# A change to a kernel

A Trainium2 kernel in raw Bass. Each change is traced through the code before it is run; then its result is given, and at the end why.

## The inputs

From the reference program:

~~~python
kernel_name = 'mk_seq_preln_d2_jaxref_r8_cf7c97'
~~~

The reference program's inputs, by name, type and shape:

~~~text
L0_attn_hidden_states: float32 [1, 1024, 512]
L0_attn_in_proj_w: float32 [10304, 512]
L0_attn_conv_weight: float32 [6144, 4]
L0_attn_conv_bias: float32 [6144]
L0_attn_dt_bias: float32 [64]
L0_attn_A_log: float32 [64]
L0_attn_D: float32 [64]
L0_attn_norm_weight: float32 [4096]
L0_attn_out_proj_w: float32 [512, 4096]
L0_ffn_gate_qweight: int32 [64, 1376]
L0_ffn_gate_scales: float32 [4, 1376]
L0_ffn_gate_qzeros: int32 [4, 172]
L0_ffn_gate_g_idx: int32 [512]
L0_ffn_up_qweight: int32 [64, 1376]
L0_ffn_up_scales: float32 [4, 1376]
L0_ffn_up_qzeros: int32 [4, 172]
L0_ffn_up_g_idx: int32 [512]
L0_ffn_down_qweight: int32 [172, 512]
L0_ffn_down_scales: float32 [10, 512]
L0_ffn_down_qzeros: int32 [10, 64]
L0_ffn_down_g_idx: int32 [1376]
L1_attn_Wq: float32 [512, 16, 32]
L1_attn_bq: float32 [16, 32]
L1_attn_Wk: float32 [512, 16, 8]
L1_attn_bk: float32 [16, 8]
L1_attn_Wv: float32 [512, 16, 8]
L1_attn_bv: float32 [16, 8]
L1_ffn_W_base: float32 [512, 512]
L1_ffn_b_base: float32 [512]
L1_ffn_W_router: float32 [8, 512]
L1_ffn_A: float32 [8, 16, 512]
L1_ffn_B: float32 [8, 512, 16]
~~~

## The kernel

This version passes the check below. Parts that the changes do not touch are left out, as marked.

~~~python
from contextlib import ExitStack
import math
import numpy as np
import concourse.bass as bass
from concourse import mybir
F32 = mybir.dt.float32
F32R = mybir.dt.float32r
BF16 = mybir.dt.bfloat16
I32 = mybir.dt.int32
U32 = mybir.dt.uint32
ALU = mybir.AluOpType
ACT = mybir.ActivationFunctionType
AX = mybir.AxisListType
P = 128
L = 1024
D = 512
KT = D // P
HALF = L // 2
NC = L // P
CH = NC // 2
H = 64
HD = 64
G = 8
HG = H // G
GW = HG * HD
NS = 128
TAPS = 4
TILES = GW // P + 2
TB, TC = TILES - 2, TILES - 1
WT = TILES + KT + GW // P
RAW = 4
# ... lines 32 to 40 stand in the diff
GU = D // GRP
GD = INTER // GRP
NI = NT * P
PACK = 8
# ... lines 45 to 51 left out
def wait(eng, sem, count):
    if isinstance(count, int) and count <= 0:
        return
    eng.wait_ge(sem, count)
def at(eng, value):
    return value if isinstance(value, int) else eng.snap(value)
def three_pass(pe, out, lhs, rhs, k_tiles, lo_ready=None, start=True):
# ... lines 59 to 64 left out
        last = pe.matmul(out, lhs(k)[1], rhs(k)[0], start=False, stop=(k == k_tiles - 1))
    return last
def mixer(nc, io, ctx, up, x_res, ident, xn_hi, xn_lo, mean_var2, rstd2, q_prep):
    def sb(name, shape, dt=F32):
        return ctx.enter_context(nc.sbuf_tensor(name, shape, dt))
    def pb(name):
        return ctx.enter_context(nc.psum_tensor(name, [P, 512], F32))
    def sem(name):
        return ctx.enter_context(nc.semaphore(name))
# ... lines 74 to 76 left out
    conv = sb("conv", [P, 2, HALF])
    gate_first = sb("gate_first", [P, KT, HALF])
    sb("spare", [P, (UP_BYTES - (nc.sbuf_base - start)) // 4])
    wr_hi, wr_lo = sb("wr_hi", [P, WT - TILES, 512], F32R), sb("wr_lo", [P, WT - TILES, 512], F32R)
    conv_w = sb("conv_taps", [P, G, TILES, TAPS + 1])
    norm_w = sb("norm_scale", [P, G, GW // P])
    halo = sb("halo", [P, TILES, TAPS - 1])
    q_buf = sb("q_buf", [P, 6, GRP])
# ... lines 85 to 98 stand in the diff
    y = sb("y", [P, GW])
    zt_hi = sb("zt_hi", [P, GW // P, P], F32R)
    zt_lo = sb("zt_lo", [P, GW // P, P], F32R)
    squares = sb("squares", [P, GW])
    state = sb("state", [P, GW])
    state_dec = sb("state_dec", [P, GW])
# ... lines 105 to 110 stand in the diff
    d_b = sb("d_cols", [P, G * (GW // P)])
    ones = sb("ones_col", [P, 1])
    head_c = sb("head_consts", [P, 4])
# ... lines 114 to 119 left out
    xnt = em[:, :, 0:D]
    gate = (gate_first, gate_second)
    w_dt = e_cum
# ... lines 123 to 129 stand in the diff
    s_raw = [sem(f"s_raw{i}") for i in range(RAW)]
# ... lines 131 to 147 stand in the diff
    s_xdt, s_xw, s_xd, s_std, s_txd, s_rs, s_wlo, s_sum = (
        sem(f"pool_{k}") for k in ("xdt", "xw", "xd", "std", "txd", "rs", "wlo", "sum"))
    MADE_IN = [(0, 1), (2, 3), (4,), (5,)]
# ... lines 151 to 161 left out
    def rows_in(last, c):
        return ROWS_IN.get(c, ()) if last else ()
# ... lines 164 to 176 left out
    LAST = NC * G - 1
# ... lines 178 to 203 left out
    def conv_tiles(g, last, c):
        def made(c):
# ... lines 206 to 216 left out
    def by_tile(ap):
        return ap.rearrange("p (j t) -> p j t", j=GW // P)
    def by_col(ap):
        return ap.unsqueeze(2).broadcast_to([P, GW // P, P])
    DT, DTW, ETOT = range(3)
    def by_head(ap):
        return ap.rearrange("p (h d) -> p h d", h=HG)
    def by_half(a):
        return a[:].rearrange("p (a c) h -> p a c h", a=2)
    def transposed(p):
        return p[:].rearrange("p (c a h) -> p a c h", c=CH, a=2)
# ... lines 228 to 234 stand in the diff
               for k in range(PART)]
    q_zero1 = q_buf[:, 3, GRP // 2:GRP // 2 + (NSC + NSD) // 2].bitcast(BF16)
    q_zero = q_buf[:, 4, 0:NSC + NSD].bitcast(I32)
# ... lines 238 to 240 left out
    def sync(sp):
        for c in range(NC):
            sp.dma_start(x_res[:, c, :], io["x"][c * P:(c + 1) * P, :]).then_inc(s_x[c], 16)
            if c == 0:
                sp.dma_start(ident[:], io["ident"]).then_inc(s_ident, 16)
            if c == 3:
                sp.dma_start(head_c[:, 0:2], io["head_c"]).then_inc(s_const, 16)
                sp.dma_start(w_dt[:], io["w_dt"]).then_inc(s_const, 16)
        sp.dma_start(conv_w[:], io["conv_w"]).then_inc(s_const, 16)
# ... lines 250 to 259 stand in the diff
            if is_zero(g) and w >= TILES + KT:
                before = w - 2 * RAW
# ... lines 262 to 299 stand in the diff
                if last and c == 0:
                    for dst, k in ((q_raw, "q_scales"), (q_zero, "q_zeros"), (q_index, "q_index"), (q_shift, "z_shift")):
                        sp.dma_start(dst, io[k]).then_inc(s_q_in, 16)
# ... lines 303 to 317 left out
        def tables():
            sp.wait_ge(s_q_out, 16 * (2 * PART + 4))
            sp.wait_ge(s_prj, 2 * G * TILES)
            sp.wait_ge(s_xc, 2 * G * TILES)
            sp.wait_ge(s_z, (G - 1) * NC + CH)
            for w in (WT - 1, TILES - 1):
                sp.wait_ge(*lo_count(G - 1, w))
# ... lines 325 to 335 left out
    def gpsimd(pool):
# ... lines 337 to 347 left out
        def group(g, last):
            for c in range(NC):
                n = g * NC + c
                st = g * (NC - 1) + c
# ... lines 352 to 380 left out
                if c > 0:
                    pool.wait_ge(s_t, st)
                    pool.wait_ge(s_xd, n + 1)
                    pool.tensor_tensor(y[:], y[:], x_d[:], ALU.add).then_inc(s_txd, 1)
                if last and c >= CH:
                    norm(n - 1, (c - 1) % 2)
                if last and c == CH + 1:
                    pool.wait_ge(s_z, (G - 1) * NC + CH)
# ... lines 389 to 391 left out
        def sum_squares(m):
            pool.wait_ge(s_sq, m + 1)
# ... lines 394 to 400 left out
        def norm(m, slot):
            pool.wait_ge(s_v, m + 1)
            pool.tensor_tensor(g_rstd[:, slot:slot + 1], ssv[:, slot:slot + 1], m_half[:], ALU.pow).then_inc(s_rs, 1)
        def w_rest(g, w):
            pool.wait_ge(s_whi, hi_count(g, w))
            pool.tensor_tensor(lo_of(w), raw_of(g, w), hi_of(w).bitcast(F32), ALU.subtract)\
# ... lines 407 to 409 left out
        pool.wait_ge(ln_rs, 1)
        for c in range(NC):
            pool.wait_ge(ln_var, 2 * (c + 1))
# ... lines 413 to 419 stand in the diff
        group(G - 1, True)
        sum_squares(LAST)
        up.rest(pool, 0, 0, 0)
        norm(LAST, (NC - 1) % 2)
        up.rest(pool, 0, 1, 1)
        rstd_of(NC - 1)
    def scalar(act):
        def w_round(g, w):
            raw_ready(act, g, w)
            if w < TILES + KT:
                act.activation(hi_of(w), raw_of(g, w), ACT.Copy).then_inc(s_whi, 1)
            else:
                k = w - TILES - KT
                act.activation(hi_of(w), w_raw[:, w % RAW, :], ACT.Copy, scale=norm_w[:, bass.ds(g, 1), k])\
                    .then_inc(s_whi, 1)
        def tile_in(T, g, j, bank=None):
            p = bank_of(j) if bank is None else bank
            act.wait_ge(s_prj, T + 1)
            wait(act, s_xc, T - 1)
            act.activation(conv[:, j % 2, :], p[:], ACT.Identity, bias=conv_w[:, bass.ds(g, 1), j, TAPS],
                           scale=conv_w[:, bass.ds(g, 1), j, TAPS - 1]).then_inc(s_cin, 1)
        def tile_silu(T, g, j, hf):
            act.wait_ge(s_tap, tapped(g, hf, j) + TAPPED[hf])
            act.activation(xbc[:, j, half_cols(hf)], conv[:, j % 2, :], ACT.Silu).then_inc(s_xc, 1)
        def z_round(m, p):
            act.wait_ge(s_z, m + 1)
            wait(act, s_out, m)
            act.activation(zt_hi[:].rearrange("p k t -> p (k t)"), p[:], ACT.Copy).then_inc(s_zhi, 1)
        def row_norm(k):
            act.wait_ge(l2_rs, k + 1)
            wait(act, l2_tr, k - 1)
            act.wait_ge(s_tap, tapped(G - 1, 1, TILES - 1) + TAPPED[1])
            act.activation(up.rows[:, k % 2, :], x_res[:, k, :], ACT.Identity, bias=mean_var2[:, k, 0:1])\
                .then_inc(l2_xn, 1)
            act.wait_ge(l2_xn, 2 * k + 1)
            act.activation(up.rows[:, k % 2, :], up.rows[:, k % 2, :], ACT.Copy, scale=rstd2[:, k:k + 1])\
# ... lines 456 to 460 left out
        def gate_silu(T, j, hf, p=p_gate):
            act.wait_ge(s_gate, T + 1)
            act.activation(gate[hf][:, j, :], p[:], ACT.Silu).then_inc(s_sg, 1)
        def group(g, last):
            for c in range(NC):
                n = g * NC + c
                left, now, later = conv_tiles(g, last, c)
                splits = () if last else SPLIT_IN.get(c, ())
# ... lines 469 to 482 stand in the diff
                    w_round(g + 1, w)
                if c % CH == 0:
                    wait(act, s_xd, n)
                if c == 0:
                    wait(act, s_out, n)
# ... lines 488 to 491 left out
                for k in rows_in(last, c):
                    row_norm(k)
                for k in rows_in(last, c):
                    row_round(k)
                for T, tg, j, _ in later:
                    tile_in(T, tg, j)
                made = gate_tile(g, last, c)
                if c == 0:
                    gate_silu(CH + n, made[1], made[2], gate_bank(c))
                act.wait_ge(s_y, n + 1)
                wait(act, s_ss, n)
                act.activation(squares[:], y[:], ACT.Square).then_inc(s_sq, 1)
                if made and 0 < c % CH < 2 or made and c == CH:
                    gate_silu(CH + n, made[1], made[2], gate_bank(c))
                z_round(n, y_bank(last, c))
                if made and c % CH >= 2:
                    gate_silu(CH + n, made[1], made[2], gate_bank(c))
        for c in range(NC):
            act.wait_ge(ln_tr, c + 1)
            act.activation(xn_hi[:, :, c * P:(c + 1) * P], (p_x, p_in)[c % 2][:].rearrange("p (k t) -> p k t", k=KT),
# ... lines 512 to 517 left out
        act.wait_ge(dt_ve, 4)
        act.activation(t_e, t_v, ACT.Abs).then_inc(dt_ac, 1)
        act.wait_ge(dt_ac, 1)
        act.activation(t_e, t_e, ACT.Exp, scale=-1.0).then_inc(dt_ac, 1)
        act.activation(head_c[:, 3:4], head_c[:, 1:2], ACT.Exp).then_inc(dt_ac, 1)
        act.wait_ge(dt_ve, 5)
        act.activation(t_r, t_w, ACT.Ln).then_inc(dt_ac, 1)
        act.wait_ge(dt_ac, 4)
        act.activation(t_rem, t_r, ACT.Exp, scale=-1.0).then_inc(dt_ac, 1)
        tile_in(0, 0, 0, p_tile)
# ... lines 528 to 536 stand in the diff
                gate_silu(2, 2, 0, p_x)
# ... lines 538 to 543 stand in the diff
        group(G - 1, True)
        row_norm(NC - 2)
        up.round_w(act, 0, 0, 0)
# ... lines 547 to 549 left out
    def vector(ve):
        def tile_taps(T, g, j, hf, steps, bank=None):
            p = bank_of(j) if bank is None else bank
            s = j % 2
            base = tapped(g, hf, j)
            for k in steps:
                if k == 0:
                    ve.wait_ge(s_cin, T + 1)
                wait(ve, s_tap, base + k)
                if k < TAPS - 1:
                    tap = TAPS - 2 - k
                    sh = TAPS - 1 - tap
                    ve.scalar_tensor_tensor(out=conv[:, s, sh:], in0=p[:, 0:HALF - sh],
                                            scalar=conv_w[:, bass.ds(g, 1), j, tap],
                                            in1=conv[:, s, sh:], op0=ALU.mult, op1=ALU.add).then_inc(s_tap, 1)
                elif hf == 0:
                    ve.tensor_copy(halo[:, j, :], p[:, HALF - TAPS + 1:]).then_inc(s_tap, 1)
                else:
                    tap = k - TAPS + 1
                    sh = TAPS - 1 - tap
                    ve.scalar_tensor_tensor(out=conv[:, s, 0:sh], in0=halo[:, j, tap:],
                                            scalar=conv_w[:, bass.ds(g, 1), j, tap],
                                            in1=conv[:, s, 0:sh], op0=ALU.mult, op1=ALU.add).then_inc(s_tap, 1)
        def variance(m, slot, ss):
            ve.wait_ge(s_ss, m + 1)
            wait(ve, s_rs, m - 1)
            ve.tensor_scalar(ssv[:, slot:slot + 1], ss, 1.0 / GW, EPS, ALU.mult, ALU.add)\
                .then_inc(s_v, 1)
        def z_rest(m, p):
            ve.wait_ge(s_zhi, m + 1)
            ve.tensor_tensor(zt_lo[:].rearrange("p k t -> p (k t)"), p[:],
                             zt_hi[:].rearrange("p k t -> p (k t)").bitcast(F32), ALU.subtract).then_inc(s_zlo, 1)
        def residual(m, c, p):
            ve.wait_ge(s_out, m + 1)
# ... lines 584 to 608 left out
        def row_rest(k):
            ve.wait_ge(l2_hi, k + 1)
            ve.tensor_tensor(xn_lo[:, :, k * P:(k + 1) * P], p_row[k][:].rearrange("p (k t) -> p k t", k=KT),
                             xn_hi[:, :, k * P:(k + 1) * P].bitcast(F32), ALU.subtract).then_inc(l2_lo, 1)
# ... lines 613 to 632 left out
        def group(g, last):
# ... lines 634 to 637 left out
            ve.tensor_scalar(d_g[:], d_b[:, bass.ds(g * (GW // P), GW // P)], 1.0, None, ALU.mult).then_inc(s_head, 1)
            for c in range(NC):
                n = g * NC + c
                st = g * (NC - 1) + c
                first = isinstance(g, int) and n == 0
                left, now, later = conv_tiles(g, last, c)
                tail = last and c >= CH
                ve.wait_ge(s_gb, n + 1)
                wait(ve, s_m, 2 * n)
                ve.tensor_tensor(gm, p_gb[:, 0:P], tri[:], ALU.mult).then_inc(s_gm, 1)
                ve.tensor_copy(b_tok[:], p_gb[:, P:2 * P]).then_inc(s_gm, 1)
                for tile in left:
# ... lines 650 to 658 stand in the diff
                if not first and not tail:
                    variance(n - 1, (c - 1) % 2, ss_bank(last, c))
                if c > 0:
# ... lines 662 to 667 stand in the diff
                    wait(ve, s_stu, st)
                    if c > 0:
                        ve.wait_ge(s_std, g * (NC - 2) + c)
                        ve.tensor_tensor(state[:], p_x[:], state_dec[:], ALU.add).then_inc(s_stu, 1)
                    else:
                        wait(ve, s_inter, st)
# ... lines 674 to 686 left out
                ve.wait_ge(s_intra, n + 1)
                if c > 0:
                    ve.wait_ge(s_txd, st)
                    ve.tensor_tensor(y[:], y[:], p[:], ALU.add).then_inc(s_y, 1)
                else:
                    ve.wait_ge(s_xd, n + 1)
                    wait(ve, s_sq, n)
                    wait(ve, s_z, n)
                    ve.tensor_tensor(y[:], x_d[:], p[:], ALU.add).then_inc(s_y, 1)
                ve.wait_ge(s_y, n + 1)
                ve.wait_ge(s_sg, g * NC + (CH if c < CH else NC))
# ... lines 698 to 718 left out
        for c in range(NC + 3):
# ... lines 720 to 737 left out
            if c == CH + 1:
                ve.tensor_copy(hi_of(WT - 1), w_dt[:]).then_inc(dt_ve, 1)
                ve.memset(t_mask, 1.0).then_inc(dt_ve, 1)
                ve.wait_ge(dt_ve, 2)
                ve.tensor_tensor(lo_of(WT - 1), w_dt[:], hi_of(WT - 1).bitcast(F32), ALU.subtract)\
                    .then_inc(s_split_dt, 1)
                ve.memset(t_mask[:, 0:HALF:P], 0.0).then_inc(s_split_dt, 1)
        for a in range(2):
            rows = slice(a * H, (a + 1) * H)
            ve.wait_ge(dt_mm, a + 1)
            ve.tensor_scalar(t_v[rows], (p_d0, p_d1)[a][rows, :], head_c[rows, 0:1], None, ALU.add)\
                .then_inc(dt_ve, 1)
        ve.wait_ge(dt_ac, 2)
        ve.tensor_scalar(t_w, t_e, 1.0, None, ALU.add).then_inc(dt_ve, 1)
        ve.wait_ge(dt_ve, 5)
        ve.tensor_scalar(t_dt, t_w, -1.0, None, ALU.add).then_inc(dt_ve, 1)
        ve.tensor_scalar(t_v, t_v, 0.0, None, ALU.max).then_inc(dt_ve, 1)
        ve.wait_ge(dt_ve, 7)
        ve.tensor_tensor(t_dt, t_e, t_dt, ALU.subtract).then_inc(dt_ve, 1)
        ve.wait_ge(dt_ve, 8)
        ve.wait_ge(dt_ac, 5)
        ve.tensor_tensor(t_dt, t_dt, t_rem, ALU.mult).then_inc(s_split_dt, 1)
        ve.wait_ge(s_split_dt, 3)
        ve.tensor_tensor(t_dt, t_dt, t_r, ALU.add).then_inc(dt_ve, 1)
        ve.tensor_scalar(head_c[:, 2:3], head_c[:, 3:4], -1.0, None, ALU.mult).then_inc(dt_ve, 1)
        ve.wait_ge(dt_ve, 10)
        ve.tensor_tensor(t_dt, t_dt, t_v, ALU.add).then_inc(ln_st, 1)
        ve.wait_ge(ln_st, NC + 1)
        ve.tensor_scalar(t_a, t_dt, head_c[:, 2:3], LOG_FLOOR, ALU.mult, ALU.max).then_inc(ln_st, 1)
        ve.wait_ge(ln_st, NC + 2)
        ve.wait_ge(s_split_dt, 2)
        ve.tensor_tensor_scan(t_cum, t_mask, t_a, 0.0, ALU.mult, ALU.add).then_inc(ln_st, 1)
        ve.wait_ge(ln_st, NC + 3)
# ... lines 771 to 792 stand in the diff
        group(G - 1, True)
        up.scale(ve, 0, 0, 0)
        variance(LAST, (NC - 1) % 2, ss_bank(True, NC))
        up.scale(ve, 0, 1, 1)
        row_rest(NC - 2)
        up.hot_down(ve)
        residual(LAST, NC - 1, p_y)
# ... lines 800 to 802 left out
    def tensor(pe):
        def conv_tile(T, g, j, hf, bank=None, made=0):
            if bank is not None:
                wait(pe, s_tap, TAPS * (j - 1))
            elif j in (1, 2, 4):
                wait(pe, s_sg, made)
            else:
                wait(pe, s_tap, tapped(g, hf, {3: 2}.get(j, j)))
            if hf == 0:
                pe.wait_ge(s_whi, hi_count(g, j))
                pe.wait_ge(*lo_count(g, j))
            three_pass(pe, (bank_of(j) if bank is None else bank)[:],
                       lambda k: (k_part(hi_of(j), k), k_part(lo_of(j), k)),
                       lambda k: (xn_hi[:, k, half_cols(hf)], xn_lo[:, k, half_cols(hf)]), KT).then_inc(s_prj, 1)
        def gate_product(g, j, hf, p=p_gate):
            if hf == 0:
                pe.wait_ge(s_whi, hi_count(g, TILES + j))
                pe.wait_ge(*lo_count(g, TILES + j))
            three_pass(pe, p[:], lambda k: (k_part(hi_of(TILES + j), k), k_part(lo_of(TILES + j), k)),
                       lambda k: (xn_hi[:, k, half_cols(hf)], xn_lo[:, k, half_cols(hf)]), KT).then_inc(s_gate, 1)
        def next_gate(g, last, n, c):
            tile = gate_tile(g, last, c)
            if tile:
# ... lines 826 to 828 left out
                elif c % CH == 2:
                    pe.wait_ge(s_tap, tapped(tg, hf, 4))
                else:
                    pe.wait_ge(s_sg, CH + n)
                gate_product(*tile, gate_bank(c))
        def sum_rows(m, ss):
            pe.wait_ge(s_sum, 2 * (m + 1))
            pe.matmul(ss, squares[:, 0:P], ones[:], start=True, stop=True).then_inc(s_ss, 1)
        def row_transpose(k, n):
# ... lines 838 to 844 stand in the diff
                wait(pe, l2_lo, {3: 2, 4: 4, 5: 5}.get(k, 0))
            for j in range(KT):
                mm = pe.transpose(k_part(p_row[k][:], j), up.rows[:, k % 2, j * P:(j + 1) * P], ident[:])
            mm.then_inc(l2_tr, 1)
        def out_product(m, p):
            wait(pe, s_res, m)
            pe.wait_ge(s_zhi, m + 1)
            three_pass(pe, p[:], lambda k: (zt_hi[:, k, :], zt_lo[:, k, :]),
                       lambda k: (hi_of(TILES + KT + k), lo_of(TILES + KT + k)), GW // P,
                       lambda: pe.wait_ge(s_zlo, m + 1)).then_inc(s_out, 1)
        def group(g, last):
            for c in range(NC):
                n = g * NC + c
                first = isinstance(g, int) and n == 0
                tail = last and c >= CH
                left, now, later = conv_tiles(g, last, c)
                cs = slice(c * P, (c + 1) * P)
                if c % CH == 0:
                    pe.wait_ge(s_xc, (2 * g + c // CH + 1) * TILES - 2)
                if c > 0:
                    pe.wait_ge(s_stu, g * (NC - 1) + c)
                elif first:
                    pe.wait_ge(s_sg, CH - 1)
                else:
                    pe.wait_ge(s_xs, n)
                for j in range(GW // P):
                    mm = pe.transpose(p_x[:, j * P:(j + 1) * P], xbc[:, j, cs], ident[:])
                mm.then_inc(s_xt, 1)
                wait(pe, s_m, 2 * n)
                if tail:
                    pe.wait_ge(s_v, n - 1)
                if c % CH == 0:
# ... lines 877 to 912 stand in the diff
                    mm.then_inc(s_inter, 1)
                if c < NC - 1:
                    pe.wait_ge(s_gm, 2 * (n + 1))
                    pe.wait_ge(s_xw, g * (NC - 1) + c + 1)
                    pe.wait_ge(s_xs, n + 1)
                    pe.matmul(p_x[:], b_tok[:], x_w[:], start=True, stop=True).then_inc(s_stn, 1)
# ... lines 919 to 925 stand in the diff
                for k in rows_in(last, c):
                    row_transpose(k, n)
                pe.wait_ge(s_m, 2 * (n + 1))
                pe.wait_ge(s_xdt, n + 1)
                if last and c == NC - 1:
                    pe.wait_ge(s_xs, n + 1)
                else:
                    wait(pe, s_zlo, n)
                for h in range(HG):
                    a, j = h % 2 * HD, h // 2
                    mm = pe.matmul(y_bank(last, c)[a:a + HD, j * P:(j + 1) * P], x_dt[:, h * HD:(h + 1) * HD],
                                   em[:, c % 2, h * P:(h + 1) * P], start=True, stop=True)
                mm.then_inc(s_intra, 1)
                next_gate(g, last, n, c)
        pe.wait_ge(s_ident, 16)
        for c in range(NC):
            pe.wait_ge(ln_xn, c + 1)
            wait(pe, ln_lo, c - 1)
            for k in range(KT):
                mm = pe.transpose((p_x, p_in)[c % 2][:, k * P:(k + 1) * P], xnt[:, c % 2, k * P:(k + 1) * P], ident[:])
            mm.then_inc(ln_tr, 1)
        pe.wait_ge(s_split_dt, 1)
        for a in range(2):
            pe.wait_ge(ln_lo, CH * (a + 1))
            three_pass(pe, (p_d0, p_d1)[a][:],
                       lambda k: (k_part(hi_of(WT - 1), k), k_part(lo_of(WT - 1), k)),
                       lambda k: (xn_hi[:, k, half_cols(a)], xn_lo[:, k, half_cols(a)]), KT).then_inc(dt_mm, 1)
        conv_tile(0, 0, 0, 0, p_tile)
        pe.wait_ge(dt_ve, 4)
        conv_tile(1, 0, 1, 0, p_d1)
# ... lines 956 to 978 stand in the diff
        pe.wait_ge(s_res, LAST)
        up.spread(pe, 0, 1, 1)
        sum_rows(LAST, ss_bank(True, NC))
        out_product(LAST, p_y)
        row_transpose(NC - 2, LAST)
        up.product(pe, 0, 0, 0)
        up.product(pe, 0, 1, 0)
        row_transpose(NC - 1, LAST)
        pe.wait_ge(l2_lo, NC - 1)
        up.spread_down(pe)
        pe.wait_ge(l2_lo, NC)
# ... lines 990 to 993 left out
def swiglu_up(nc, io, ctx, up, at_place, xn_hi, xn_lo, h_hi, h_ring, h_rows, h_put, wd_hi, wd_lo, q_prep, early):
    sb = at_place
    def sem(name):
        return ctx.enter_context(nc.semaphore(name))
# ... lines 998 to 1003 left out
    up.rows = h_lo[:].bitcast(F32)
# ... lines 1005 to 1016 left out
    f_zero = sem("f_zero")
    f_gu, f_d, f_shift, f_scales, f_scales_d, f_hot = (
        sem(f"f_{k}") for k in ("gu", "d", "shift", "scales", "scales_d", "hot"))
# ... lines 1020 to 1039 left out
    def load_q(sp, t, m):
        row = at(sp, (3 * t + m) * P)
# ... lines 1042 to 1062 left out
    def sync(sp):
        def put_h(t, hf):
            sp.wait_ge(s_hl[hf], (2 - hf) * (t + 1))
            row = at(sp, t * P)
# ... lines 1067 to 1073 left out
        for dst, src, s_in in early:
# ... lines 1075 to 1084 left out
    def zeros(pool):
        for a in (sc_d, zp_d, hot_d):
            pool.memset(a[:], 0.0).then_inc(f_zero, 1)
# ... lines 1088 to 1147 left out
    def scale(ve, t, m, slot):
# ... lines 1149 to 1190 left out
    def spread(pe, t, m, slot):
# ... lines 1192 to 1206 left out
        for k in range(KT):
            r = slice(m * D + k * P, m * D + (k + 1) * P)
            mm = pe.matmul(p_s[slot][:, k * P:(k + 1) * P], hot_gu[:, r], sc_gu[:, cols], start=True, stop=True)
# ... lines 1210 to 1239 left out
    up.tables, up.zeros, up.rest, up.round_w, up.unpack, up.scale = tables, zeros, rest, round_w, unpack, scale
# ... lines 1241 to 1256 left out
def token_tiles(nc, io, ctx, x_res, h_hi, h_ring, h_rows, h_put, wd_hi, wd_lo, ident, prod, wkv_raw, w_in):
    def sb(name, shape, dt=F32):
        return ctx.enter_context(nc.sbuf_tensor(name, shape, dt))
    def pb(name):
        return ctx.enter_context(nc.psum_tensor(name, [P, 512], F32))
    def sem(name):
        return ctx.enter_context(nc.semaphore(name))
# ... lines 1264 to 1276 left out
    rows = sb("rows23", [P, 2, D])
# ... lines 1278 to 1302 left out
    s_a, s_t2, s_t3, s_t4, s_b, s_r, s_c, s_dl = (
# ... lines 1304 to 1468 left out
        ve.scalar_tensor_tensor(out=b_two[:], in0=b_two[:].bitcast(F32), scalar=ident[0:2, 0:1], in1=b_rest,
                                op0=ALU.mult, op1=ALU.add).then_inc(w_bias, 1)
# ... lines 1471 to 1559 left out
    def _(pe):
        def down(i, k0, k1):
            hi, lo = h_hi[:, :, i * P:(i + 1) * P], h_ring[:, i % 2, :, :]
            for k in range(k0, k1):
                for n, (x, w) in enumerate(((hi, wd_hi), (hi, wd_lo), (lo, wd_hi))):
                    mm = pe.matmul(p_a[:], x[:, k, :], w[:, k, :], start=(k == 0 and n == 0),
# ... lines 1566 to 1573 left out
        def step(i):
# ... lines 1575 to 1577 left out
            if live(b):
                pe.wait_ge(a_rows2, b + 1)
                wait(pe, a_n2, 2 * b)
                for k in range(KT):
                    mm = pe.transpose(p_t2[:, k * P:(k + 1) * P], rows2[:, k * P:(k + 1) * P], ident[:])
# ... lines 1583 to 1600 left out
            if live(d):
                pe.wait_ge(a_hw, d + 1)
                for n, (x, w) in enumerate(((hw_hi, wl_hi), (hw_hi, wl_lo), (hw_lo, wl_hi))):
                    if n == 2:
                        pe.wait_ge(v_lo4, d + 1)
                    mm = pe.matmul(p_c[:], x[:], w[:], start=False, stop=(n == 2))
                mm.then_inc(s_dl, 1)
            if live(c):
                pe.wait_ge(v_n3, c + 1)
                wait(pe, v_lo3, c)
                for k in range(KT):
                    mm = pe.transpose(p_t3[:, k * P:(k + 1) * P], rows3[:, k * P:(k + 1) * P], ident[:])
                mm.then_inc(s_t3, 1)
            down_start(i + 1)
            if live(c):
# ... lines 1616 to 1625 left out
                for k in range(KT):
                    for n, (x, w) in enumerate(((n3_hi, wb_hi), (n3_hi, wb_lo), (n3_lo, wb_hi))):
                        mm = pe.matmul(p_c[:], x[:, k, :], w[:, k, :], start=False, stop=False)
# ... lines 1629 to 1632 left out
def program(nc, io):
    with ExitStack() as outer:
        def sb(ctx, name, shape, dt=F32):
            return ctx.enter_context(nc.sbuf_tensor(name, shape, dt))
        x_res = sb(outer, "x_res", [P, NC, D])
        ident = sb(outer, "identity", [P, P])
        mean_var = sb(outer, "mean_var2", [P, NC, 2])
        rstd = sb(outer, "rstd2", [P, NC])
        q_prep = {k: nc.dram_tensor(f"q_{k}", shape, dt, kind="Internal").ap() for k, shape, dt in (
            ("sc_gu", [PART, P, NSC], BF16), ("sc_d", [PART, P, NSD], BF16), ("zp_gu", [P, NSC], BF16),
            ("zp_d", [P, NSD], BF16), ("gi_gu", [P, NGI], F32), ("gi_d", [P, NGD], F32))}
# ... lines 1644 to 1696 left out
def layouts(v):
    f = {k: np.ascontiguousarray(np.asarray(a)) for k, a in v.items()}
    io = {"x": f["L0_attn_hidden_states"].reshape(L, D)}
    wi = f["L0_attn_in_proj_w"]
    inner = H * HD
    gate, x, b, c, dt = np.split(wi, np.cumsum([inner, inner, G * NS, G * NS]), axis=0)
# ... lines 1703 to 1708 left out
    ow = f["L0_attn_out_proj_w"].reshape(D, G, GW // P, P).transpose(1, 2, 3, 0)
    io["w"] = np.concatenate([cw, gw, ow], axis=1).reshape(G * WT, P, 512)
    dt2 = np.concatenate([dt, dt], axis=0)
    io["w_dt"] = dt2.reshape(P, KT, P).transpose(2, 1, 0).reshape(P, 512)
    kw = np.concatenate([f["L0_attn_conv_weight"], f["L0_attn_conv_bias"][:, None]], axis=1)
    io["conv_w"] = conv_rows(np.split(kw, [inner, inner + G * NS])).transpose(2, 0, 1, 3)
    io["norm_w"] = f["L0_attn_norm_weight"].reshape(G, GW // P, P).transpose(2, 0, 1)
    hc = np.stack([f["L0_attn_dt_bias"], f["L0_attn_A_log"]], axis=1)
    io["head_c"] = np.concatenate([hc, hc], axis=0)
# ... lines 1718 to 1740 stand in the diff
        return np.pad(a, w)
    gu = [np.repeat(pad(f[f"L0_ffn_{m}_qweight"], NI, 1), 8, axis=0).reshape(KT, P, NT, P).transpose(2, 1, 0, 3)
          .reshape(NT, P, 512) for m in ("gate", "up")]
    dn = np.repeat(pad(f["L0_ffn_down_qweight"], NI // 8, 0), 8, axis=0).reshape(NT, P, D)
    io["q"] = np.stack([gu[0], gu[1], dn], axis=1).reshape(3 * NT, P, 512)
    scales = [np.concatenate([pad(f[f"L0_ffn_{m}_scales"], NI, 1) for m in ("gate", "up")], axis=1),
              f["L0_ffn_down_scales"]]
    zeros = [np.concatenate([pad(f[f"L0_ffn_{m}_qzeros"], NI // 8, 1) for m in ("gate", "up")], axis=1),
# ... lines 1749 to 1774 left out
    io = {k: nc.dram_tensor(k, a.shape, mybir.dt.from_np(a.dtype), kind="ExternalInput").ap()
          for k, a in arrays.items()}
# ... lines 1777 to 1780 left out
~~~

## The check

Each version is built for the chip and then run in the instruction-level simulator with its race detector on. The run must end, and the outputs must be finite and agree with the reference within bounds. A version can fail by a data race, a semaphore race, a deadlock, NaN or inf, wrong values, a read of memory that it has not written, or a refusal by the build. The simulator fills memory that was never written with NaN and refuses most reads of bytes that still belong to an earlier tile.

## Change 1, to the kernel above

~~~diff
--- before.py
+++ after.py
@@ -32,9 +32,6 @@
 EPS = 1e-5
 LOG_FLOOR = -87.0
 PART = 3
-NTHR = 63
-KD = PART + PART * HG + NTHR
-MASK = -32768.0
 INTER = 1376
 GRP = 128
 NT = -(-INTER // P)
@@ -85,14 +82,11 @@
     q_index_i = sb("qi_words", [P, NGI + NGD + PACK], I32)
     q_index_f = sb("qi_f", [P, NGI + NGD])
     xbc = sb("xbc", [P, TILES, L])
-    d_lhs = sb("decay_lhs", [KD, 2, P], BF16)
-    d_rhs = sb("decay_rhs", [KD, 2, HG * P], BF16)
     em = sb("em", [P, 2, HG * P])
     b_tok = sb("b_tok", [P, P])
     xs = sb("xs", [P, GW])
     gate_second = sb("gate_second", [P, KT, HALF])
     e_cum = sb("e_cum", [P, GW])
-    head_rows = sb("own_head", [KD, GW // P, P], BF16)
     x_dt = sb("x_dt", [P, GW])
     x_w = sb("x_w", [P, GW])
     x_d = sb("x_d", [P, GW])
@@ -105,6 +99,7 @@
     dt_t = sb("dt_t", [P, NC, H])
     dtw_t = sb("dtw_t", [P, NC, H])
     etot_t = sb("etot_t", [P, NC, H])
+    ncum_t = sb("ncum_t", [P, NC, H])
     head_g = sb("head_g", [P, 3, NC, HG])
     d_g = sb("d_g", [P, GW // P])
     tri = sb("tri_mask", [P, P])
@@ -123,7 +118,7 @@
     p_tile, p_gate, p_d0, p_d1 = pb("p_tile"), pb("p_gate"), pb("p_d0"), pb("p_d1")
     p_x, p_in, p_y, p_gb = pb("p_x"), pb("p_in"), pb("p_y"), pb("p_gb")
     gm = p_gb[:, 2 * P:3 * P]
-    parts = nc.dram_tensor("cum_parts", [G, PART, HG, L], BF16, kind="Internal").ap()
+    cum_rows, e_rows = (nc.dram_tensor(k, [NC, H, P], F32, kind="Internal").ap() for k in ("cum_rows", "e_cum_rows"))
     w_rows = io["w"].rearrange("n p c -> (n p) c")
     s_x = [sem(f"s_x{i}") for i in range(NC)]
     s_ident, s_const = sem("s_ident"), sem("s_const")
@@ -131,17 +126,17 @@
     s_graw = sem("s_graw")
     s_dl = [sem("s_dl0"), sem("s_dl1")]
     s_parts = sem("s_parts")
-    s_dconst = sem("s_dconst")
+    s_ecl = sem("s_ecl")
     ln_st, ln_var, ln_rs, ln_xn, ln_tr, ln_hi, ln_lo = (sem(f"ln_{k}") for k in "abcdefg")
     dt_mm, dt_ve, dt_ac, dt_tp = (sem(f"dt_{k}") for k in ("mm", "ve", "ac", "tp"))
     s_split_dt = sem("s_split_dt")
     s_q_in, s_q_z, s_q_i, s_q_op, s_q_out = sem("s_q_in"), sem("s_q_z"), sem("s_q_i"), sem("s_q_op"), sem("s_q_out")
     l2_st, l2_var, l2_rs, l2_xn, l2_tr, l2_hi, l2_lo = (
         sem(f"l2_{k}") for k in ("st", "var", "rs", "xn", "tr", "hi", "lo"))
-    s_xt, s_gb, s_d, s_prj, s_gate, s_ss, s_out, s_inter, s_intra, s_stn = (
-        sem(f"pe_{k}") for k in ("xt", "gb", "d", "prj", "gate", "ss", "out", "inter", "intra", "stn"))
-    s_xs, s_e, s_ec, s_cin, s_xc, s_sg, s_zhi, s_sq, s_whi = (
-        sem(f"act_{k}") for k in ("xs", "e", "ec", "cin", "xc", "sg", "zhi", "sq", "whi"))
+    s_xt, s_gb, s_prj, s_gate, s_ss, s_out, s_inter, s_intra, s_stn = (
+        sem(f"pe_{k}") for k in ("xt", "gb", "prj", "gate", "ss", "out", "inter", "intra", "stn"))
+    s_xs, s_e, s_cin, s_xc, s_sg, s_zhi, s_sq, s_whi = (
+        sem(f"act_{k}") for k in ("xs", "e", "cin", "xc", "sg", "zhi", "sq", "whi"))
     s_head = sem("ve_head")
     s_gm, s_m, s_tap, s_zlo, s_res, s_t, s_y, s_z, s_stu, s_v, s_wloo = (
         sem(f"ve_{k}") for k in ("gm", "m", "tap", "zlo", "res", "t", "y", "z", "stu", "v", "wloo"))
@@ -228,7 +223,7 @@
     t_v, t_a, t_dt, t_r, t_rem = (xbc[:, j, HALF:L] for j in range(5))
     t_e, t_cum = em[:, 0, 0:HALF], em[:, 1, 0:HALF]
     t_w = y[:]
-    t_parts = [x[:, 0:GW // 2].bitcast(BF16) for x in (x_dt, x_w, x_d)]
+    t_ecum = x_d[:]
     t_mask = squares[:, 0:GW // 2].bitcast(BF16)
     q_raw, q_rest = q_buf[:, 0, 0:NSC + NSD], q_buf[:, 1, 0:NSC + NSD]
     q_parts = [q_buf[:, 2 + k // 2, k % 2 * (GRP // 2):k % 2 * (GRP // 2) + (NSC + NSD) // 2].bitcast(BF16)
@@ -250,10 +245,6 @@
         sp.dma_start(norm_w[:], io["norm_w"]).then_inc(s_const, 16)
         sp.dma_start(tri[:], io["tri"]).then_inc(s_const, 16)
         sp.dma_start(d_b[:], io["d_rows"]).then_inc(s_const, 16)
-        sp.dma_start(head_rows[:], io["head_rows"]).then_inc(s_dconst, 16)
-        for i in range(2):
-            sp.dma_start(d_lhs[:, i, :], io["d_lhs"]).then_inc(s_dconst, 16)
-            sp.dma_start(d_rhs[:, i, :], io["d_rhs"]).then_inc(s_dconst, 16)
         def load_w(g, w):
             row = at(sp, (g * WT + w) * P)
             before = w - RAW if w >= RAW else w + (WT - 1 - w) // RAW * RAW - WT
@@ -262,38 +253,44 @@
             split, count = lo_count(g, before)
             wait(sp, split, at(sp, count))
             sp.dma_start(w_raw[:, w % RAW, :], w_rows[bass.ds(row, P), :]).then_inc(s_raw[w % RAW], 16)
-        def load_d(g, c):
+        def load_cum(g, c):
             n = g * NC + c
-            lhs_row, rhs_row = at(sp, g * PART * HG), at(sp, g * PART)
-            wait(sp, s_d, n - 1)
-            cs = slice(c * P, (c + 1) * P)
-            sp.dma_start(d_lhs[PART:PART + PART * HG, c % 2, :],
-                         parts.rearrange("g k h t -> (g k h) t")[bass.ds(lhs_row, PART * HG), cs])\
-                .then_inc(s_dl[c % 2], 16)
-            sp.dma_start(d_rhs[0:PART, c % 2, :].rearrange("k (h t) -> k h t", h=HG),
-                         parts.rearrange("g k h t -> (g k) h t")[bass.ds(rhs_row, PART), :, cs])\
-                .then_inc(s_dl[c % 2], 16)
+            wait(sp, s_intra, n - 1)
+            row = at(sp, g + c * G)
+            sp.dma_start(em[:, c % 2, :], cum_rows.rearrange("c (g h) t -> (c g) (h t)", g=G)[bass.ds(row, 1), :]
+                         .broadcast_to([P, HG * P])).then_inc(s_dl[c % 2], 16)
+        def load_e_cum(g, c):
+            wait(sp, s_t, g * (NC - 1) + c - 1)
+            row = at(sp, g + c * G)
+            own = e_rows.rearrange("c (g j a) t -> (c g) a j t", g=G, a=2)[bass.ds(row, 1)]
+            for a in range(2):
+                sp.dma_start(by_tile(e_cum[a * HD:(a + 1) * HD, :]),
+                             own[:, a, :, :].broadcast_to([HD, GW // P, P])).then_inc(s_ecl, 16)
         for w in range(RAW):
             load_w(0, w)
         for j in range(KT):
             sp.dma_start(raw_of(0, TILES + j), w_rows[(TILES + j) * P:(TILES + j + 1) * P, :]).then_inc(s_graw, 16)
         for w in range(RAW, TILES):
             load_w(0, w)
-        for k in range(PART):
-            wait(sp, dt_ve, 12 + k)
+        for rows, made in ((cum_rows, (ln_st, NC + 3)), (e_rows, (dt_ac, 6))):
+            sp.wait_ge(*made)
             for a in range(2):
-                sp.dma_start(parts[:, k, :, a * HALF:(a + 1) * HALF], t_parts[k][a * H:(a + 1) * H, :])\
-                    .then_inc(s_parts, 16)
-        sp.wait_ge(s_parts, 16 * PART * 2)
-        sp.wait_ge(s_dconst, 80)
-        load_d(0, 0)
-        load_d(0, 1)
+                heads_a = (t_cum if rows is cum_rows else t_ecum)[a * H:(a + 1) * H, :]
+                sp.dma_start(rows[a * CH:(a + 1) * CH].rearrange("c h t -> h c t"),
+                             heads_a.rearrange("h (c t) -> h c t", t=P)).then_inc(s_parts, 16)
+        sp.wait_ge(s_parts, 16 * 4)
+        load_cum(0, 0)
+        sp.wait_ge(dt_tp, 4)
+        sp.wait_ge(dt_ve, 11)
+        load_cum(0, 1)
         def group(g, last):
             for c in range(NC):
+                if c + 1 < NC:
+                    load_e_cum(g, c + 1)
                 if c + 2 < NC:
-                    load_d(g, c + 2)
+                    load_cum(g, c + 2)
                 elif not last:
-                    load_d(g + 1, c + 2 - NC)
+                    load_cum(g + 1, c + 2 - NC)
                 if not last:
                     for w in {0: (0, 1, 2, 3), 1: (4, 5), 2: (6, 7), 4: (8, 9)}.get(c, ()):
                         load_w(g + 1, w)
@@ -413,7 +410,7 @@
             pool.tensor_tensor(rstd[:, c:c + 1], rstd[:, c:c + 1], m_half[:], ALU.pow).then_inc(ln_rs, 1)
         for w in FIRST:
             w_rest(0, w)
-        pool.wait_ge(s_parts, 16 * PART * 2)
+        pool.wait_ge(s_parts, 16 * 4)
         group(0, False)
         with pool.Fori(1, G - 1) as g:
             group(g, False)
@@ -469,14 +466,10 @@
                 act.wait_ge(s_xt, n + 1)
                 wait(act, s_xdt, n)
                 act.activation(xs[:], p_x[:], ACT.Copy).then_inc(s_xs, 1)
-                act.wait_ge(s_d, n + 1)
-                wait(act, s_intra, n - 1)
-                if last and c >= CH:
-                    act.activation(e_cum[:], p_in[:], ACT.Exp).then_inc(s_ec, 1)
-                for k, p in enumerate((p_d0, p_d1)):
-                    act.activation(em[:, c % 2, k * 512:(k + 1) * 512], p[:], ACT.Exp).then_inc(s_e, 1)
-                if c > 0 and not (last and c >= CH):
-                    act.activation(e_cum[:], p_in[:], ACT.Exp).then_inc(s_ec, 1)
+                act.wait_ge(s_dl[c % 2], 16 * (g * (NC // 2) + c // 2 + 1))
+                for h in range(HG):
+                    decay = em[:, c % 2, h * P:(h + 1) * P]
+                    act.activation(decay, decay, ACT.Exp, bias=ncum_t[:, c, bass.ds(g * HG + h, 1)]).then_inc(s_e, 1)
                 for T, tg, j, _ in now:
                     tile_in(T, tg, j)
                 for w in splits:
@@ -528,9 +521,12 @@
         tile_in(1, 0, 1, p_d1)
         gate_silu(0, 0, 0)
         gate_silu(1, 1, 0, p_in)
+        act.wait_ge(ln_st, NC + 3)
+        act.activation(t_ecum, t_cum, ACT.Exp).then_inc(dt_ac, 1)
         act.wait_ge(dt_tp, 3)
         act.activation(by_half(dtw_t), transposed(p_gb), ACT.Exp).then_inc(dt_ac, 1)
-        act.activation(by_half(etot_t), transposed(p_d0), ACT.Exp).then_inc(dt_ac, 1)
+        act.wait_ge(dt_tp, 4)
+        act.activation(by_half(etot_t), transposed(p_y), ACT.Exp).then_inc(dt_ac, 1)
         for j in range(TILES):
             tile_silu(j, 0, j, 0)
             if j == 0:
@@ -538,6 +534,7 @@
             if j + 2 < TILES:
                 tile_in(j + 2, 0, j + 2, (p_tile, p_d1)[j % 2])
         gate_silu(3, 3, 0)
+        act.wait_ge(dt_ve, 13)
         group(0, False)
         with act.Fori(1, G - 1) as g:
             group(g, False)
@@ -650,9 +647,10 @@
                     tile_taps(*tile, range(3, TAPPED[tile[3]]))
                 ve.wait_ge(s_gm, 2 * (n + 1))
                 for k in range(2):
-                    ve.wait_ge(s_e, 2 * n + k + 1)
+                    ve.wait_ge(s_e, HG * n + (k + 1) * (HG // 2))
                     m = em[:, c % 2, k * 512:(k + 1) * 512].rearrange("p (h t) -> p h t", h=HG // 2)
-                    ve.tensor_tensor(m, m, gm.unsqueeze(1).broadcast_to([P, HG // 2, P]), ALU.mult)\
+                    ve.scalar_tensor_tensor(out=m, in0=m, scalar=1.0, in1=gm.unsqueeze(1).broadcast_to([P, HG // 2, P]),
+                                            op0=ALU.min, op1=ALU.mult)\
                         .then_inc(s_m, 1)
                 for tile in now:
                     tile_taps(*tile, range(TAPPED[tile[3]]))
@@ -662,6 +660,7 @@
                     ve.wait_ge(s_inter, st)
                     wait(ve, s_sq, n)
                     wait(ve, s_z, n)
+                    ve.wait_ge(s_ecl, 32 * st)
                     ve.tensor_tensor(y[:], p_in[:], e_cum[:], ALU.mult).then_inc(s_t, 1)
                 if c < NC - 1:
                     ve.wait_ge(s_stn, st + 1)
@@ -771,22 +770,16 @@
         cum_c = t_cum.rearrange("p (c t) -> p c t", t=P)
         ve.tensor_tensor(t_rem.rearrange("p (c t) -> p c t", t=P), cum_c[:, :, P - 1:P].broadcast_to([P, CH, P]),
                          cum_c, ALU.subtract).then_inc(dt_ve, 1)
-        ve.tensor_copy(t_parts[0], t_cum).then_inc(dt_ve, 1)
-        ve.wait_ge(dt_ve, 12)
-        ve.tensor_tensor(t_r, t_cum, t_parts[0], ALU.subtract).then_inc(ln_st, 1)
-        ve.wait_ge(ln_st, NC + 4)
-        ve.tensor_copy(t_parts[1], t_r).then_inc(dt_ve, 1)
-        ve.wait_ge(dt_ve, 13)
-        ve.tensor_tensor(t_parts[2], t_r, t_parts[1], ALU.subtract).then_inc(dt_ve, 1)
         tile_taps(0, 0, 0, 0, range(TAPS), p_tile)
         ve.wait_ge(dt_tp, 3)
         ve.tensor_copy(by_half(dt_t), transposed(p_y)).then_inc(dt_ve, 1)
+        ve.tensor_scalar(by_half(ncum_t), transposed(p_d0), -1.0, None, ALU.mult).then_inc(dt_ve, 1)
         for j in range(1, TILES):
             tile_taps(j, 0, j, 0, range(TAPS), (p_tile, p_d1)[j % 2])
-        ve.wait_ge(dt_ac, 7)
-        ve.wait_ge(dt_ve, 15)
+        ve.wait_ge(dt_ac, 8)
+        ve.wait_ge(dt_ve, 13)
         ve.tensor_tensor(dtw_t[:], dtw_t[:], dt_t[:], ALU.mult).then_inc(dt_ve, 1)
-        ve.wait_ge(dt_ve, 16)
+        ve.wait_ge(dt_ve, 14)
         group(0, False)
         with ve.Fori(1, G - 1) as g:
             group(g, False)
@@ -838,7 +831,7 @@
             pe.wait_ge(l2_xn, 2 * (k + 1))
             pe.wait_ge(s_tap, tapped(G - 1, 1, TILES - 1) + TAPPED[1])
             if p_row[k] is p_d1:
-                pe.wait_ge(s_e, 2 * (n + 1))
+                wait(pe, l2_lo, {2: 1}.get(k, 0))
                 if k == NC - 2:
                     up.scaled(pe)
             elif p_row[k] is p_tile:
@@ -877,36 +870,20 @@
                     pe.wait_ge(s_xc, (2 * g + c // CH + 1) * TILES)
                 pe.transpose(p_gb[:, P:2 * P], xbc[:, TB, cs], ident[:])
                 pe.matmul(p_gb[:, 0:P], xbc[:, TB, cs], xbc[:, TC, cs], start=True, stop=True).then_inc(s_gb, 1)
-                pe.wait_ge(s_dl[c % 2], 32 * (g * (NC // 2) + c // 2 + 1))
-                if c > 0:
-                    wait(pe, s_t, g * (NC - 1) + c - 1)
-                    for j in range(GW // P):
-                        pe.matmul(p_in[:, j * P:(j + 1) * P], head_rows[:, j, :], d_lhs[:, c % 2, :],
-                                  start=True, stop=True)
-                wait(pe, s_e, 2 * n)
-                wait(pe, s_res, n - 2 if tail and c > CH else n - 1)
-                wait(pe, s_v, n - 1)
                 if first:
                     pe.wait_ge(s_tap, TILES * TAPS)
-                for k in rows_in(last, c - 1):
-                    pe.wait_ge(l2_lo, k + 1)
-                for k, p in enumerate((p_d0, p_d1)):
-                    mm = pe.matmul(p[:], d_lhs[:, c % 2, :], d_rhs[:, c % 2, k * 512:(k + 1) * 512],
-                                   start=True, stop=True)
-                mm.then_inc(s_d, 1)
                 for tile in now:
                     conv_tile(*tile, made=CH + n)
                 if c == 1:
                     pe.wait_ge(s_whi, (g + 1) * WT)
                     pe.wait_ge(*lo_count(g, WT - 1))
                 if not first and not tail:
-                    pe.wait_ge(s_e, 2 * n + 1)
                     out_product(n - 1, out_bank(last, c))
-                    pe.wait_ge(s_e, 2 * (n + 1))
+                    wait(pe, s_v, n - 1)
                     sum_rows(n - 1, ss_bank(last, c))
                 if c > 0:
                     pe.wait_ge(s_stu, g * (NC - 1) + c)
-                    pe.wait_ge(s_ec, g * (NC - 1) + c)
+                    wait(pe, s_t, g * (NC - 1) + c - 1)
                     for j in range(GW // P):
                         mm = pe.matmul(p_in[:, j * P:(j + 1) * P], state[:, j * P:(j + 1) * P], xbc[:, TC, cs],
                                        start=True, stop=True)
@@ -919,7 +896,8 @@
                 for tile in later:
                     conv_tile(*tile, made=CH + n)
                 if tail:
-                    pe.wait_ge(s_e, 2 * n + 1)
+                    pe.wait_ge(s_res, n - 1)
+                    pe.wait_ge(s_v, n - 1)
                     sum_rows(n - 1, ss_bank(last, c))
                     pe.wait_ge(s_sg, LAST + 1)
                     out_product(n - 1, out_bank(last, c))
@@ -956,23 +934,27 @@
         gate_product(0, 0, 0)
         gate_product(0, 1, 0, p_in)
         pe.wait_ge(dt_ve, 11)
-        for src, dst in ((t_dt, p_y), (t_rem, p_gb), (None, p_d0)):
+        for src, dst in ((t_dt, p_y), (t_rem, p_gb), (t_cum, p_d0)):
             for b in range(CH):
-                rows_c = src[:, b * P:(b + 1) * P] if src is not None \
-                    else t_cum[:, (b + 1) * P - 1:(b + 1) * P].broadcast_to([P, P])
-                mm = pe.transpose(dst[:, b * P:(b + 1) * P], rows_c, ident[:])
+                mm = pe.transpose(dst[:, b * P:(b + 1) * P], src[:, b * P:(b + 1) * P], ident[:])
             mm.then_inc(dt_tp, 1)
         gate_product(0, 2, 0, p_x)
         for j in range(2, TILES):
             conv_tile(j, 0, j, 0, (p_tile, p_d1)[j % 2])
+            if j == 2:
+                pe.wait_ge(dt_ve, 12)
+                for b in range(CH):
+                    mm = pe.transpose(p_y[:, b * P:(b + 1) * P],
+                                      t_cum[:, (b + 1) * P - 1:(b + 1) * P].broadcast_to([P, P]), ident[:])
+                mm.then_inc(dt_tp, 1)
         pe.wait_ge(s_sg, 1)
         gate_product(0, 3, 0)
-        pe.wait_ge(dt_ve, 15)
+        pe.wait_ge(dt_ve, 13)
         group(0, False)
         with pe.Fori(1, G - 1) as g:
             group(g, False)
         group(G - 1, True)
-        pe.wait_ge(s_e, 2 * (LAST + 1))
+        pe.wait_ge(l2_lo, 3)
         pe.wait_ge(s_v, LAST)
         up.spread(pe, 0, 0, 0)
         pe.wait_ge(l2_lo, NC - 2)
@@ -1718,23 +1700,6 @@
     io["d_rows"] = np.repeat(f["L0_attn_D"], HD).reshape(G * (GW // P), P).T
     io["ident"] = np.eye(P, dtype=np.float32)
     io["tri"] = np.triu(np.ones((P, P), np.float32))
-    t = np.arange(P)
-    thr = 2 * np.arange(1, NTHR + 1)
-    lhs = np.zeros((KD, P), np.float32)
-    lhs[:PART] = 1
-    lhs[PART + PART * HG:] = t[None] >= thr[:, None]
-    rhs = np.zeros((KD, HG, P), np.float32)
-    for k in range(PART):
-        for h in range(HG):
-            rhs[PART + k * HG + h, h] = -1
-    rhs[PART + PART * HG:] = MASK * (t[None] < thr[:, None])[:, None, :]
-    own = np.zeros((KD, GW // P, P), np.float32)
-    for k in range(PART):
-        for h in range(HG):
-            own[PART + k * HG + h, h // 2, h % 2 * HD:(h % 2 + 1) * HD] = 1
-    io["head_rows"] = own.astype(np.dtype("bfloat16"))
-    io["d_lhs"] = lhs.astype(np.dtype("bfloat16"))
-    io["d_rhs"] = rhs.reshape(KD, HG * P).astype(np.dtype("bfloat16"))
     def pad(a, n, axis):
         w = [(0, 0)] * a.ndim
         w[axis] = (0, n - a.shape[axis])
~~~

### Trace

1. Hunks in order.
- Constants NTHR, KD and MASK go.
- `d_lhs`, `d_rhs` and `head_rows` go; `ncum_t` comes.
- DRAM `parts` becomes `cum_rows` and `e_rows`, each [8, 64, 128] F32.
- `s_ecl` replaces `s_dconst`; `s_d` and `s_ec` go.
- `t_ecum` takes the bytes of `x_d`.
- Sync: `load_cum` fills `em`, `load_e_cum` fills `e_cum`, and four stores count on `s_parts`.
- Pool: its `s_parts` wait becomes 64.
- Scalar: eight Exp in place per chunk, a `t_ecum` Exp in the prologue, `etot_t` read from p_y, and a dt_ve 13 wait.
- Vector: min/mult mask, `s_ecl` wait, `ncum_t`, new dt_ve totals.
- PE: decay products and their waits go, t_cum goes to p_d0, a later transpose to p_y, new waits for rows and sums.
- The host tables go.

2. Prologue counts. On dt_ve: weight copy 1, mask 2, bias adds 3 and 4, `t_w` 5, `t_dt` 6, `t_v` 7, subtract 8, add 9, `head_c` 10, `t_rem` 11. Then `dt_t` is 12, `ncum_t` 13, `dtw_t` 14, which agrees with waits 12, 13 and 14. On dt_ac: Abs 1, Exp 2, head Exp 3, Ln 4, `t_rem` Exp 5, `t_ecum` 6, `dtw_t` 7, `etot_t` 8. Sync's `(dt_ac, 6)` and Vector's 8 fit. The scan makes ln_st NC+3. The removed NC+4 increment has no printed waiter left.

3. Can the new dt_tp 4 close a cycle? Scalar stops at `act.wait_ge(dt_tp, 4)`. PE must first pass `gate_product(0, 2, 0, p_x)` and conv_tile 2, which waits s_tap 4. Those taps need s_cin 1, and Scalar issued `tile_in(0...)` before its stop. PE then waits dt_ve 12: Vector has done the taps of tile 0 and needs only dt_tp 3. The printed loop on Scalar holds no weight rounding, so conv_tile 2 does not depend on a rounding after the stop. No cycle appears.

4. Is p_y safe for its second use? `pe.wait_ge(dt_ve, 12)` follows the `dt_t` read. Scalar's `etot_t` read makes dt_ac 8. PE's next p_y write is the intra product, behind s_m, which Vector raises after `ve.wait_ge(dt_ac, 8)`. For p_d0, the `ncum_t` read makes dt_ve 13, which PE waits for before group 0.

5. Does the first load overwrite `t_e` or `t_cum`? `load_cum(0, 0)` covers `t_e`, whose last reader precedes the scan through chained dt_ve waits; s_parts 64 stands behind the scan. `load_cum(0, 1)` covers `t_cum`. Its readers are the stores and the Exp (both within s_parts 64), the transposes (dt_tp 4) and `t_rem` (dt_ve 11). All are awaited. `w_dt` shares `e_cum`; its reads end at s_split_dt 1, before the scan.

6. Layouts. Stores: partition a*64+h and column c*128+t go to row (a*4+c, h, t). `"c (g h) t -> (c g) (h t)"` has g stride 1024 and c stride 8192, so the merge holds and row g + 8c is right. For `e_rows`, head = 2j+a lands on partitions a*64 up, tile j, as the removed `own` table placed it. Shape [1,4,128] broadcasts to [64,4,128]. Repeating the source is allowed; each destination element is named once. `ncum_t` holds -cum with token on the partition, so Exp gives exp(cum_t - cum_s). Store to DRAM and load back are ordered by `sp.wait_ge(s_parts, 16 * 4)`, four stores of 16. The DMA page of the Trainium skill says the full count means all data has landed.

7. em rotation. Chunk n is loaded after s_intra n-1, meaning the product of n-2 is complete. For n=0 and 1 the wait vanishes; n=2 waits 1; n=63 waits 62. Scalar waits 16*(4g + c//2 + 1): 16 at n=0 and n=1, 32 at n=2, 512 at n=62. Two loads of one parity never overlap, since the second needs the product that followed the first. On s_e, chunk n adds 8; Vector waits 8n+4 and 8n+8. These halves match heads 0..3 and 4..7.

8. e_cum rotation. The load for c waits s_t 7g+c-1, the previous multiply; for c=1 of group 1 that is 7. Two DMAs give 32, and `ve.wait_ge(s_ecl, 32 * st)` has st = 1 at the first, 8 at group 1 c=1, 56 at the last. The next load is behind the multiply that waited, so no foreign increments can satisfy it.

9. Could sync now block too early? In iteration 0 it waits for intra of chunk 0 before loading weights of the next group; in iteration 1 it also waits for the multiply of chunk 1. That multiply needs `s_inter`, and PE before it waits `s_whi` (g+1)*14, weights of the current group. The slot formula makes `load_w(g+1, 0)` wait on the current group's weight 12, so those loads were issued earlier. Scalar's next-group roundings stand after the em Exp. SPLIT_IN and the later loads are left out, so a stall through them cannot be excluded from print.

10. Values above the diagonal. There cum_t - cum_s is positive and may pass 88, so Exp may give +inf. The mask then computes min(inf, 1)=1, times a tri-masked zero, which is 0. On and below the diagonal cum does not rise, so min leaves the value. No inf*0 arises. An intermediate inf in `em` is possible, and only a check on instruction outputs would object, or one on instruction inputs. `scalar_tensor_tensor` with one PSUM input and immediate 1.0 is legal; Scalar's [P,1] bias is too.

11. PSUM in the groups. `out_product` waits s_res n-1 itself, then `wait(pe, s_v, n - 1)` guards the sum bank. The p_in product waits s_t for its previous reader; at n=1 the old gate reader is behind s_sg 3. In the tail, s_res n-1 is needed before sum_rows(n-1). Could Vector's residual(n-2) need that sum? The ending has `variance(LAST...)` with no residual(LAST-1) beside it, while PE waits `s_res, LAST` first, so residual(n-1) belongs inside chunk n, and residual(n-2) precedes. No cycle.

12. Rows in the tail. The waits {2: 1} for p_d1 and {3: 2, 4: 4, 5: 5} for p_tile imply rows 0, 2, 6 in p_d1. Row 2 awaits row 0; `pe.wait_ge(l2_lo, 3)` before `up.spread` awaits row 2. Row 0 follows the tail's s_v n-1, which covers the last sum if it used p_d1. The bank functions are left out.

13. Space shrinks: 512+4096+1024 bytes leave and 2048 come. `t_ecum` in `x_d` is read by the store before Pool writes it, by Pool's s_parts 64.

14. Weighing: no certain fault is found. The riskiest new access is the DMA into `em` over `t_cum`, closed by `sp.wait_ge(dt_tp, 4)` and `sp.wait_ge(dt_ve, 11)`. What remains is the intermediate inf, the unseen bank functions and the weight schedule. The forecast is a pass.

Verdict before the run: it passes the check (chance of passing: 77 in 100).

### Result

The version produced NaN or inf.

~~~text
NonfiniteError: dt.float32@em_set:[[2048, 128], [1, 128]]_acted has 2150 nonfinite elements, 13.12255859375%
~~~

## Trying a fix

Step 10 named this fault and waved it through. `em` has row stride 2048; the message's 128 by 128 view is one head's slice, and 2150 of its 16384 values are nonfinite at the Exp. `ALU.min` comes too late; the exponent needs the bound.

~~~diff
--- before.py
+++ after.py
@@ -100,5 +100,5 @@
     dtw_t = sb("dtw_t", [P, NC, H])
     etot_t = sb("etot_t", [P, NC, H])
-    ncum_t = sb("ncum_t", [P, NC, H])
+    cum_cols = sb("cum_cols", [P, NC, H])
     head_g = sb("head_g", [P, 3, NC, HG])
     d_g = sb("d_g", [P, GW // P])
@@ -128,4 +128,5 @@
     s_parts = sem("s_parts")
     s_ecl = sem("s_ecl")
+    s_gap = sem("s_gap")
     ln_st, ln_var, ln_rs, ln_xn, ln_tr, ln_hi, ln_lo = (sem(f"ln_{k}") for k in "abcdefg")
     dt_mm, dt_ve, dt_ac, dt_tp = (sem(f"dt_{k}") for k in ("mm", "ve", "ac", "tp"))
@@ -470,5 +471,10 @@
                 for h in range(HG):
                     decay = em[:, c % 2, h * P:(h + 1) * P]
-                    act.activation(decay, decay, ACT.Exp, bias=ncum_t[:, c, bass.ds(g * HG + h, 1)]).then_inc(s_e, 1)
+                    act.activation(decay, decay, ACT.Relu, bias=cum_cols[:, c, bass.ds(g * HG + h, 1)],
+                                   scale=-1.0).then_inc(s_gap, 1)
+                act.wait_ge(s_gap, HG * (n + 1))
+                for h in range(HG):
+                    decay = em[:, c % 2, h * P:(h + 1) * P]
+                    act.activation(decay, decay, ACT.Exp, scale=-1.0).then_inc(s_e, 1)
                 for T, tg, j, _ in now:
                     tile_in(T, tg, j)
@@ -774,5 +780,5 @@
         ve.wait_ge(dt_tp, 3)
         ve.tensor_copy(by_half(dt_t), transposed(p_y)).then_inc(dt_ve, 1)
-        ve.tensor_scalar(by_half(ncum_t), transposed(p_d0), -1.0, None, ALU.mult).then_inc(dt_ve, 1)
+        ve.tensor_scalar(by_half(cum_cols), transposed(p_d0), 1.0, None, ALU.mult).then_inc(dt_ve, 1)
         for j in range(1, TILES):
             tile_taps(j, 0, j, 0, range(TAPS), (p_tile, p_d1)[j % 2])
~~~

Relu gives max(cum_s - cum_t, 0), so Exp with scale -1 never sees a positive exponent and keeps the decay on and below the diagonal. `s_gap` gains 8 per chunk and its wait counts all of them before Exp rereads `em`. `s_e` and `dt_ve` totals stay, no bytes are added, and one semaphore is added after more were removed. The main risk is a second fault in the unseen bank functions or weight schedule. Chance of passing: 77 in 100.

The patched version passed the check.

The run confirms that bounding the exponent before Exp clears the message, in the simulator only; it was not run on a chip. The patch cures the overflow at the cost of eight more Scalar activations per chunk. `op0=ALU.min` stays and is now redundant. The forecast's "on and below the diagonal" is wrong: `em` has s on the partitions, and `np.triu` keeps t >= s, on and above it.

## Why change 1 failed

The deciding rule comes from the message: an activation's result must be finite, even where a later instruction discards it. Before the change, `MASK` added -32768 to the exponent ahead of Exp for each even threshold above t and at most s. Only an odd s with t = s - 1 escaped, a single step that `LOG_FLOOR` holds to 87.

On a chip the code's own arithmetic points to no harm: min(inf, 1) is 1, and the `tri` zero in `gm` makes it 0. The Trainium skill's ScalarE page gives exp of +Inf as +Inf; a large finite input goes by the function's saturation entry. Only the checker objects, likely.

The trace in hindsight. Step 10 reached the exact place and closed it wrongly. It wrote that "Exp may give +inf" and that "only a check on instruction outputs would object", then treated that check as doubtful. The stated check lists "NaN or inf" among its failures, so the final masked zero settles nothing. The step also named the wrong triangle: the positive exponents lie below the diagonal of `em`, where t < s.

Step 1 listed the removal of `MASK` and its thresholds without asking what they protected. The new code drops the mask and keeps the floor. The floor bounds one scan step, while a difference over several steps has no such bound, so the overflow could be read from the print.

Step 14 listed the intermediate inf as a leftover risk and still forecast a pass. The semaphore totals in steps 2, 7 and 8 and the bytes in step 13 hold; the patched version keeps those totals and adds one semaphore of its own.

To carry over. When a change moves a mask or clamp from before an Exp to after it, bound the exponent over the whole tile, including elements later discarded. If the check rejects inf on the way, a finite result after masking does not save the version.
